# A change to a kernel

A Trainium2 kernel in raw Bass. Each change is traced through the code before it is run; then its result is given, and at the end why.

## The inputs

From the reference program:

~~~python
kernel_name = 'mk_xattn_ffn_d1_seqx_r8_42ee46'
~~~

The reference program's inputs, by name, type and shape:

~~~text
x: float32 [16, 100, 256]
ctx_2048: float32 [16, 1444, 256]
L0_xattn_Wq: float32 [256, 256]
L0_xattn_bq: float32 [256]
L0_xattn_Wkv: float32 [256, 512]
L0_xattn_bkv: float32 [512]
L0_xattn_Wp: float32 [256, 256]
L0_xattn_bp: float32 [256]
L0_ffn_Wr: float32 [256, 8]
L0_ffn_br: float32 [8]
L0_ffn_W1: float32 [256, 1024]
L0_ffn_b1: float32 [1024]
L0_ffn_W2: float32 [1024, 256]
L0_ffn_b2: float32 [256]
L0_ffn_A1: float32 [8, 16, 256]
L0_ffn_B1: float32 [8, 1024, 16]
L0_ffn_A2: float32 [8, 16, 1024]
L0_ffn_B2: float32 [8, 256, 16]
~~~

## The kernel

This version passes the check below. Parts that the changes do not touch are left out, as marked.

~~~python
from contextlib import ExitStack
import concourse.bass as bass
import numpy as np
from concourse import mybir
F32 = mybir.dt.float32
BF16 = mybir.dt.bfloat16
F16 = mybir.dt.float16
ALU = mybir.AluOpType
ACT = mybir.ActivationFunctionType
AX = mybir.AxisListType
RMAX = bass.bass_isa.ReduceOp.max
ds = bass.ds
P = 128
BATCH, SEQ, D = 16, 100, 256
H, HD = 16, 16
NQ = BATCH * SEQ
NK = 16 * 1444
E, R, FF = 8, 16, 1024
DC = D // P
FC = FF // P
LORA_SCALE = 2.0
EPS = 1e-5
QMAX = 127.0
PMAX = 255.0
SMIN = 1e-8
RNE = 12582912.0
INT_STEP = 2.0 ** -24
QT_TILES = 13
NQP = QT_TILES * P
XTILES = 16
TPS = 4
STEP = TPS * P
Q_STEPS = XTILES // TPS
K_STEPS = NK // STEP
STEPS = Q_STEPS + K_STEPS + 1
RING = 3
LOOP_AT = Q_STEPS + 1
LOOP_N = (STEPS - 1 - RING - LOOP_AT) // RING
BODIES = 12
CHUNKS = 2 * BODIES
CSTEP = 962
CSIZE = NK - (CHUNKS - 1) * CSTEP
CHALF = CSIZE // 2
JOBS = 2 * QT_TILES
BLOCKS, BODY_C = 4, 3
QB = NQ // BLOCKS
GROUPS, GT = 15, 4
BTILES = GROUPS * GT
TILES = BODY_C * BTILES + 1
LASTK = NK - P
DUP = BODY_C * BTILES * P - LASTK
YR = 5
LAG_SUM, LAG_PV = 2, 3
SINGLE = (2, 6, 10, 14)
JOBS_AT = [1 if s in SINGLE else 2 for s in range(GROUPS)]
REGION = BTILES * P
REGIONS = [(0, REGION), (REGION, REGION), (2 * REGION, NK - 2 * REGION)]
KROWS = ((0, 0), (16, 0), (32, 0), (48, 1), (64, 1), (80, 2))
QROWS = ((0, 0), (16, 1), (32, 2), (48, 0), (64, 1), (80, 0))
NROW = 6 * HD
MROW = NROW + 3
VCH = 20
VPARTS = GROUPS // 5
SLOTS_BLOCK = BODY_C * JOBS + 2
SLOTS_HEAD = BLOCKS * SLOTS_BLOCK + 2
assert sum(JOBS_AT) == JOBS and CSIZE % 2 == 0 and DUP == 64
assert Q_STEPS + 1 + RING * LOOP_N <= STEPS - 2
EPI_SLOT = 6
ITEMS = FC * E
BATCH_I = 8
AR, CR = 4, 16
R_STEPS = 8 + 2 * 9 + 1
class Step:
    def __init__(self, first, i=None):
        self.first, self.i = first, i
        self.n = first if i is None else first + RING * i
        self.r = first % RING
    def uses(self, since):
        u = (self.first - since) // RING + 1
        return u if self.i is None else u + self.i
    def __add__(self, k):
        return Step(self.first + k, self.i)
def prep_slots(eng, slot):
    for k in range(-1, LOOP_AT):
        slot(Step(k))
    with eng.Fori(0, LOOP_N) as i:
        for s in range(RING):
            slot(Step(LOOP_AT + s, i))
    for k in range(LOOP_AT + RING * LOOP_N, STEPS + 1):
        slot(Step(k))
def has(k, first=0):
    return k.i is not None or first <= k.first < STEPS
def build(nc, x, ctx, Wq, bq, Wkv, bkv, Wp, bp, Wr, br, W1, b1, W2, b2, A1, B1, A2, B2, out):
    stack = ExitStack()
    with stack:
        def sem(name):
            return stack.enter_context(nc.semaphore(name))
        def dram(name, shape, dt):
            return nc.dram_tensor(name, shape, dt, kind="Internal").ap()
        def tensors(st):
            return lambda name, shape, dt: st.enter_context(nc.sbuf_tensor(name, shape, dt))
        kT_d = dram("kT_parts", (3, D, NK), BF16)
        qT_d = dram("qT_parts", (3, D, XTILES * P), BF16)
        v32_d = dram("v_float", (TILES * P, D), F32)
        v_d = dram("v_int", (H * 9, P, VCH * HD), F16)
        vx_d = dram("v_int_last", (H, P, HD), F16)
        x_rows, ctx_rows = x.rearrange("b s d -> (b s) d"), ctx.rearrange("b s d -> (b s) d")
        psum = stack.enter_context(nc.psum_tensor("psum", [P, 8, 512], F32))
        sb = tensors(stack)
        identf = sb("identf", [P, P], F32)
        identb = sb("identb", [P, P], BF16)
        ones = sb("ones", [P, 1], F32)
        ones_x = sb("ones_x", [P, 1], F32)
        sel = sb("sel", [P, HD + 1], F32)
        vabs = sb("vabs", [P, D], F32)
        vscale = sb("vscale", [P, D], F32)
        vinv = sb("vinv", [P, D], F32)
        vmax = sb("vmax", [P, D], F32)
        O = sb("O", [SEQ, BLOCKS * H + 1, BLOCKS, HD], F32)
        with ExitStack() as st:
            sb = tensors(st)
            src = sb("src", [P, RING, TPS, D], F32)
            srcT = sb("srcT", [P, RING, DC, STEP], F32)
            kv = sb("kv", [P, RING, TPS, 2 * D], F32)
            kq = sb("kq", [P, RING, TPS * H, HD], F32)
            kscale = sb("kscale", [P, RING, TPS * H], F32)
# ... lines 127 to 135 left out
            xsq = sb("xsq", [P, QT_TILES, D], F32)
            stat = sb("stat", [P, 3, QT_TILES], F32)
        with ExitStack() as st:
            sb = tensors(st)
            K3 = sb("K3", [P, 2, NK], BF16)
            QT = sb("QT", [P, 3, NQP], BF16)
            mpart = sb("mpart", [P, QT_TILES, CHUNKS], F32)
            mx = sb("mx", [P, 3, QT_TILES], F32)
            m3 = sb("m3", [P, 3, QT_TILES], BF16)
            mT = sb("mT", [3 * QT_TILES, P], BF16)
            vwin = sb("vwin", [P, VPARTS, VCH, HD], F16)
            vxw = sb("vxw", [P, HD], F16)
            pv_s = sb("pv_s", [P, QB], F32)
# ... lines 149 to 210 left out
        src_turned, src_copied = sem("src_turned"), sem("src_copied")
        projected, biased = sem("projected"), sem("biased")
        abs_done, scale_done, inv_done, scaled, rounded_k, kprime = (
            sem("abs_done"), sem("scale_done"), sem("inv_done"), sem("scaled"), sem("rounded_k"), sem("kprime"))
        k_turned, part0, rest0, part1, part2 = sem("k_turned"), sem("part0"), sem("rest0"), sem("part1"), sem("part2")
        v_step_max, v_max = sem("v_step_max"), sem("v_max")
        k_stored = [sem(f"k_stored{r}") for r in range(RING)]
        v_stored = [sem(f"v_stored{r}") for r in range(RING)]
        v_absmax, v_scaled = sem("v_absmax"), sem("v_scaled")
        vin_in, vin_scaled, vo_ready, vo_stored = sem("vin_in"), sem("vin_scaled"), sem("vo_ready"), sem("vo_stored")
        vx_in, vx_scaled, vx_round, vx_zero, vx_stored = sem("vx_in"), sem("vx_scaled"), sem("vx_round"), sem("vx_zero"), sem("vx_stored")
        k_in = [sem(f"k_in{r}") for r in range(3)]
        q_in, m_in = sem("q_in"), sem("m_in")
        v_in = [sem(f"v_in{q}") for q in range(VPARTS)]
        vxw_in = sem("vxw_in")
        main_init, ones_ready, ring_init = sem("main_init"), sem("ones_ready"), sem("ring_init")
        s1_ready, s1_free = sem("s1_ready"), sem("s1_free")
        m_step, m3_ready, mt_copied = sem("m_step"), sem("m3_ready"), sem("mt_copied")
# ... lines 229 to 244 left out
        def wait_prep_stores(eng):
            for r in range(RING):
                last = Step(STEPS - 1 - (STEPS - 1 - r) % RING)
                eng.wait_ge(k_stored[r], 48 * last.uses(r))
                eng.wait_ge(v_stored[r], 16 * last.uses(Q_STEPS + (r - Q_STEPS) % RING))
        def kv_psum(j):
            return psum[:, 2 + j, :]
        ct_psum, kt_psum = psum[:, 0:2, :], psum[:, 6:8, :]
        def s1_buf(n):
            return psum[:, 2 * (n % 2):2 * (n % 2) + 2, :]
        def s2_bank(j):
            return psum[:, 4 + j % 2, 0:QB]
        PV, SUM = psum[:, 6, 0:QB], psum[:, 7, 0:QB]
        def block_of(h, b):
            return BLOCKS * h + b
        def groups_before(h, b, c):
            return BODY_C * GROUPS * block_of(h, b) + GROUPS * c
        def tiles_before(h, b, c):
            return TILES * block_of(h, b) + 1 + BTILES * c
        def body_of(h, b, c):
            return BODIES * h + BODY_C * b + c
        PRO_SLOTS = BODIES * JOBS + 2
        def s1_at(h, b, c, pass1):
            if pass1:
                return PRO_SLOTS + SLOTS_HEAD * h + SLOTS_BLOCK * b + JOBS * c
            return PRO_SLOTS + SLOTS_HEAD * (H - 1) + 2 * b
        def bodies(eng, body, head_start=lambda h, pass1: None):
            with eng.Fori(0, H - 1) as h:
                head_start(h, True)
                with eng.Fori(0, BLOCKS) as b:
                    body(h, b, 0, True)
                    with eng.Fori(1, BODY_C) as c:
                        body(h, b, c, True, later=True)
                body(h, None, None, True)
            head_start(H - 1, False)
            with eng.Fori(0, BLOCKS) as b:
                body(H - 1, b, 0, False)
                with eng.Fori(1, BODY_C) as c:
                    body(H - 1, b, c, False, later=True)
        FW = 16 * (10 + E + E * DC)
        T2 = psum[:, 4:6, 0:QB]
        def item(i):
            pair, e, f2 = i // (2 * E), i % (2 * E) // 2, i % 2
            return 2 * pair + f2, e, 2 * (pair % 2) + f2
# ... lines 289 to 395 left out
            def then(ins):
                nonlocal n
                n += 1
                ins.then_inc(r_step, 1)
                dve.wait_ge(r_step, n)
            def per_row(v):
                return v.unsqueeze(2).to_broadcast([SEQ, BATCH, E])
# ... lines 403 to 513 left out
            def t2_batch(b, k):
                pe.wait_ge(c_made, AR + ITEMS * b + BATCH_I * (k + 1))
                if k == 0:
                    pe.wait_ge(t2_copied, b)
                for f2 in range(2):
                    for g in range(4):
                        i = BATCH_I * k + 2 * g + f2
                        f, e, _ = item(i)
                        last = pe.matmul(psum[32 * g:32 * g + R, 4 + e // 4, 0:QB], a2T[:, f, e * R:(e + 1) * R],
                                         act_c[:, i % CR, :], start=(f == 0), stop=(f == FC - 1), skip_group_check=True)
                last.then_inc(t2_done_c, 1)
# ... lines 525 to 566 left out
        def _(sp):
# ... lines 568 to 574 left out
            def key_row(k):
                if k.i is None and k.first == STEPS - 1:
                    return NK - STEP
                return (k.n - Q_STEPS) * STEP
            def load(k):
                if not has(k, Q_STEPS):
                    return
                if k.i is not None or k.first >= Q_STEPS + RING:
                    sp.wait_ge(src_turned, k.n - RING + 1)
                sp.dma_start(src[:, k.r, :, :], ctx_rows[ds(key_row(k), STEP), :].rearrange("(t p) d -> p t d", p=P))\
                    .then_inc(src_in[k.r], 16)
            def store_v(k):
                if not has(k, Q_STEPS):
                    return
                sp.wait_ge(biased, TPS * (k.n + 1))
                if k.i is None and k.first == STEPS - 1:
                    sp.dma_start(v32_d[(TILES - 1) * P:TILES * P, :], kv[:, k.r, TPS - 1, D:2 * D])\
                        .then_inc(v_stored[k.r], 16)
                else:
                    sp.dma_start(v32_d[ds(key_row(k), STEP), :].rearrange("(t p) d -> p t d", p=P),
                                 kv[:, k.r, :, D:2 * D]).then_inc(v_stored[k.r], 16)
            def store_k(k):
                if not has(k):
                    return
                for i, made in enumerate((part0, part1, part2)):
                    sp.wait_ge(made, k.n + 1)
                    sp.sem_inc(sp_passed, 1)
                    new = 0
                    if k.i is None and k.first < Q_STEPS:
                        dst = qT_d[i, :, k.first * STEP:(k.first + 1) * STEP]
                    elif k.i is None and k.first == STEPS - 1:
                        new = STEP - NK % STEP
                        dst = kT_d[i, :, NK - STEP + new:NK]
                    else:
                        dst = kT_d[i, :, ds(key_row(k), STEP)]
                    sp.dma_start(dst.rearrange("(c p) n -> p c n", p=P), part[i][:, k.r, :, new:STEP])\
                        .then_inc(k_stored[k.r], 16)
            def slot(k):
                load(k + RING)
                store_v(k)
                store_k(k + -1)
            prep_slots(sp, slot)
            wait_prep_stores(sp)
            sp.wait_ge(k_turned, STEPS)
            sp.wait_ge(v_max, STEPS - Q_STEPS)
            def load_region(head, parity, r):
                at, size = REGIONS[r]
                for row, i in KROWS:
                    sp.dma_start(K3[row:row + HD, parity, at:at + size],
                                 kT_d[i, ds(head * HD, HD), at:at + size]).then_inc(k_in[r], 16)
            def load_q(head, ring):
                for row, i in QROWS:
                    sp.dma_start(QT[row:row + HD, ring, :], qT_d[i, ds(head * HD, HD), 0:NQP]).then_inc(q_in, 16)
            load_q(0, 0)
            for r in range(3):
                load_region(0, 0, r)
            sp.wait_ge(q_in, 96)
            load_q(1, 1)
            for r in range(3):
                sp.wait_ge(k_in[r], 96)
                load_region(1, 1, r)
            with sp.Fori(0, 9) as c:
                sp.wait_ge(vo_ready, c)
                sp.dma_start(vin[:], v32_d[ds(c * VCH * P, VCH * P), :].rearrange("(t p) d -> p t d", p=P))\
                    .then_inc(vin_in, 16)
                sp.wait_ge(vo_ready, c + 1)
                sp.dma_start(v_d.rearrange("(h c) p n -> c p h n", c=9)[ds(c, 1), :, :, :].rearrange("c p h n -> (c p) h n"),
                             vo[:].rearrange("p h t d -> p h (t d)")).then_inc(vo_stored, 16)
            sp.dma_start(vinx[:], v32_d[(TILES - 1) * P:TILES * P, :]).then_inc(vx_in, 16)
            sp.wait_ge(vx_zero, 1)
            sp.dma_start(vx_d.rearrange("h p d -> p h d"), vox[:]).then_inc(vx_stored, 16)
            sp.wait_ge(vx_stored, 16)
            sp.wait_ge(vo_stored, 16 * 9)
            for q in range(VPARTS):
                sp.dma_start(vwin[:, q, :, :].rearrange("p t d -> p (t d)"), v_d[q, :, :]).then_inc(v_in[q], 16)
            sp.dma_start(vxw[:], vx_d[0, :, :]).then_inc(vxw_in, 16)
            def next_values(h, b, c, last):
                carry = 0 if last else (BODY_C * b + c + 1) // BODIES
                for q in range(VPARTS):
                    sp.wait_ge(pv_done, YR + groups_before(h, b, c) + 5 * (q + 1))
                    sp.dma_start(vwin[:, q, :, :].rearrange("p t d -> p (t d)"),
                                 v_d[ds((h + carry) * 9 + 3 * ((c + 1) % BODY_C) + q, 1), :, :]
                                 .rearrange("a p n -> (a p) n")).then_inc(v_in[q], 16)
            def blocks(h, b, last, refill):
                head = (h if last else h + (b + 1) // BLOCKS)
                for c in range(BODY_C):
                    next_values(h, b, c, last)
                    if c == 0:
                        sp.wait_ge(pv_done_x, block_of(h, b) + 1)
                        sp.dma_start(vxw[:], vx_d[ds(head, 1), :, :].rearrange("a p n -> (a p) n"))\
                            .then_inc(vxw_in, 16)
                    if refill:
                        nxt = (h + 2) % H
                        load_region(nxt, h % 2, c)
            with sp.Fori(0, H - 1) as h:
                sp.wait_ge(q_in, 96 * (h + 2))
                load_q((h + 2) % H, (h + 2) % 3)
                with sp.Fori(0, BLOCKS - 1) as b:
                    blocks(h, b, False, False)
                blocks(h, BLOCKS - 1, False, True)
            with sp.Fori(0, BLOCKS) as b:
                blocks(H - 1, b, True, False)
            sp.wait_ge(s1_free, 2 + s1_at(H - 1, BLOCKS, 0, False) + 2)
            sp.dma_start(x1[:], x.rearrange("b s d -> s b d")).then_inc(x1_in, 16)
            sp.dma_start(wp[:], Wp.rearrange("(c p) n -> p c n", p=P)).then_inc(fw_in, 16)
            sp.dma_start(bp_r[:], bp.partition_broadcast(SEQ)).then_inc(fw_in, 16)
            sp.dma_start(wr[:], Wr.rearrange("(c p) n -> p c n", p=P)).then_inc(fw_in, 16)
            sp.dma_start(br_r[:], br.partition_broadcast(SEQ)).then_inc(fw_in, 16)
            sp.dma_start(w1[:], W1.rearrange("(c p) n -> p c n", p=P)).then_inc(fw_in, 16)
# ... lines 684 to 694 left out
            with sp.Fori(0, BLOCKS) as b:
                sp.wait_ge(block_done, b + 1)
                sp.dma_start(out.rearrange("b s d -> s b d")[:, ds(BLOCKS * b, BLOCKS), :], res[:]).then_inc(out_stored, 16)
            sp.wait_ge(out_stored, 16 * BLOCKS)
        @block.gpsimd
        def _(pool):
            pool.memset(identf[:], 0.0).then_inc(zeroed, 1)
            pool.memset(identb[:], 0.0).then_inc(zeroed, 1)
            pool.memset(sel[:], 0.0).then_inc(zeroed, 1)
            pool.memset(ones[:], INT_STEP).then_inc(zeroed, 1)
            pool.memset(ones_x[:], INT_STEP).then_inc(zeroed, 1)
            pool.memset(xn[:, QT_TILES:XTILES, :], 0.0).then_inc(zeroed, 1)
            pool.wait_ge(zeroed, 6)
            pool.memset(xn[NQ % P:P, QT_TILES - 1, :], 0.0).then_inc(zeroed, 1)
            pool.wait_ge(zeroed, 7)
            diag = dict(compare_op=ALU.not_equal, fill=1.0, base=0, pattern=[[-1, P]], channel_multiplier=1)
            pool.affine_select(out=identf[:], in_=identf[:], **diag).then_inc(ident_ready, 1)
            pool.affine_select(out=identb[:], in_=identb[:], **diag).then_inc(ident_ready, 1)
            for g in range(4):
                pool.affine_select(out=sel[:, 0:HD], in_=sel[:, 0:HD], compare_op=ALU.not_equal, fill=1.0,
                                   base=-32 * g, pattern=[[-1, HD]], channel_multiplier=1).then_inc(zeroed, 1)
                pool.wait_ge(zeroed, 8 + 2 * g)
                pool.affine_select(out=sel[:, HD:HD + 1], in_=sel[:, HD:HD + 1], compare_op=ALU.not_equal, fill=1.0,
                                   base=-32 * g, pattern=[[-1, 1]], channel_multiplier=1).then_inc(zeroed, 1)
                pool.wait_ge(zeroed, 9 + 2 * g)
            pool.memset(ones_x[0:DUP, :], 0.0).then_inc(ident_ready, 1)
            def slot(k):
                if has(k):
# ... lines 723 to 727 left out
                    for t in range(TPS):
                        last = pool.tensor_tensor(
                            out3[:, t, :, :], view[:, t, :, :],
                            kinv[:, k.r, t * H:(t + 1) * H].unsqueeze(2).to_broadcast([P, H, HD]), ALU.mult)
                    last.then_inc(scaled, 1)
                    pool.wait_ge(rounded_k, k.n + 1)
                    pool.tensor_tensor(kq[:, k.r, :, :], kq[:, k.r, :, :],
                                       kscale[:, k.r, :].unsqueeze(2).to_broadcast([P, TPS * H, HD]), ALU.mult)\
                        .then_inc(kprime, 1)
                j = k + -1
                if has(j):
                    pool.wait_ge(part1, j.n + 1)
                    if j.i is not None or j.first >= RING:
# ... lines 741 to 743 left out
            prep_slots(pool, slot)
            pool.wait_ge(v_max, STEPS - Q_STEPS)
            pool.partition_all_reduce(vabs[:], vmax[:], P, RMAX).then_inc(v_absmax, 1)
            pool.wait_ge(k_turned, STEPS)
            wait_prep_stores(pool)
            pool.wait_ge(v_scaled, 2)
# ... lines 750 to 753 left out
            pool.wait_ge(vx_in, 16)
            pool.tensor_tensor(vinx[:], vinx[:], vinv[:], ALU.mult).then_inc(vx_scaled, 1)
            pool.wait_ge(vx_round, 1)
            pool.memset(vox[0:DUP, :, :], 0.0).then_inc(vx_zero, 1)
            two_ones = float(np.array([0x3F803F80], np.uint32).view(np.float32)[0])
            for parity in range(2):
                pool.memset(K3[NROW:MROW, parity, :].bitcast(F32), two_ones).then_inc(ones_ready, 1)
            pool.wait_ge(vx_stored, 16)
            pool.wait_ge(vo_stored, 16 * 9)
# ... lines 763 to 783 left out
        def _(act):
# ... lines 785 to 788 left out
            act.mul(bq_r[:], bq_r[:], HD ** -0.5).then_inc(wq_scaled, 1)
            def slot(k):
                j = k + 1
                if has(j):
                    act.wait_ge(src_turned, j.n + 1)
                    if j.i is not None or j.first >= RING:
                        act.wait_ge(projected, TPS * (j.n - RING + 1))
                    act.activation(srcT[:, j.r, :, :], ct_psum, ACT.Copy).then_inc(src_copied, 1)
                j = k + -1
                if has(j):
                    act.wait_ge(k_turned, j.n + 1)
                    if j.i is not None or j.first >= RING:
                        act.wait_ge(k_stored[j.r], 48 * (j.uses(j.r) - 1))
                        act.wait_ge(part2, j.n - RING + 1)
                    act.activation(part[0][:, j.r, :, :], kt_psum, ACT.Copy).then_inc(part0, 1)
                    act.wait_ge(rest0, j.n + 1)
                    act.activation(part[1][:, j.r, :, :], rest[:, j.r, :, :], ACT.Copy).then_inc(part1, 1)
            prep_slots(act, slot)
            def mt_copy(head, at):
                act.wait_ge(s1_ready, at + 2)
                act.wait_ge(m_in, 16 * head)
                act.activation(mT[:], psum[0:3 * QT_TILES, 0, :].bitcast(BF16)[:, 0:P], ACT.Copy)\
                    .then_inc(mt_copied, 1)
                act.wait_ge(mt_copied, head + 1)
                act.sem_inc(s1_free, 2)
                act.dma_start(QT[NROW:MROW, head % 3, :].rearrange("r (t c) -> r t c", c=P), mT[:]).then_inc(m_in, 16)
            mt_copy(0, PRO_SLOTS - 2)
            act.wait_ge(vx_stored, 16)
# ... lines 817 to 820 left out
            act.wait_ge(table_ready, 1)
            def body(h, b, c, pass1, later=False):
                if b is None:
                    mt_copy(h + 1, s1_at(h, BLOCKS, 0, True))
# ... lines 825 to 851 left out
        def _(dve):
# ... lines 853 to 874 left out
            def slot(k):
                if has(k):
# ... lines 877 to 883 left out
                    for j in range(TPS):
                        dve.wait_ge(projected, TPS * k.n + j + 1)
                        dve.tensor_tensor(kv[:, k.r, j, 0:width], kv_psum(j)[:, 0:width], bias[:], ALU.add)\
                            .then_inc(biased, 1)
                    dve.wait_ge(biased, TPS * (k.n + 1))
                    dve.tensor_reduce(kinv[:, k.r, :].rearrange("p (t h) -> p t h", t=TPS),
                                      kv[:, k.r, :, 0:D].rearrange("p t (h d) -> p t h d", h=H), AX.X, ALU.max,
# ... lines 891 to 894 left out
                    dve.wait_ge(scale_done, k.n + 1)
                    dve.reciprocal(kinv[:, k.r, :], kscale[:, k.r, :]).then_inc(inv_done, 1)
                    if not query:
                        dve.wait_ge(v_max, k.n - Q_STEPS)
                        dve.tensor_reduce(vmax4[:], kv[:, k.r, :, D:2 * D].rearrange("p t d -> p d t"), AX.X,
                                          ALU.max, apply_absolute_value=True).then_inc(v_step_max, 1)
# ... lines 901 to 907 left out
                if has(k):
                    if not query:
                        dve.wait_ge(v_step_max, k.n - Q_STEPS + 1)
                        dve.tensor_tensor(vmax[:], vmax[:], vmax4[:], ALU.max).then_inc(v_max, 1)
                    dve.wait_ge(scaled, k.n + 1)
                    dve.tensor_scalar(kq[:, k.r, :, :], kq[:, k.r, :, :], RNE, -RNE, ALU.add, ALU.add)\
                        .then_inc(rounded_k, 1)
            prep_slots(dve, slot)
            dve.wait_ge(v_absmax, 1)
            dve.tensor_scalar(vscale[:], vabs[:], 1.0 / QMAX, SMIN, ALU.mult, ALU.max).then_inc(v_scaled, 1)
            dve.wait_ge(v_scaled, 1)
            dve.reciprocal(vinv[:], vscale[:]).then_inc(v_scaled, 1)
            dve.wait_ge(k_turned, STEPS)
            dve.memset(PV, 0.0).then_inc(main_init, 1)
            dve.memset(SUM, 1.0).then_inc(main_init, 1)
            wait_prep_stores(dve)
            def job(cp, t, j, at, n):
                dve.wait_ge(s1_ready, at + n + 1)
                dve.tensor_reduce(mpart[:, t, ds(2 * cp + j, 1)], s1_buf(n)[:, :, 0:CHALF], AX.XY, ALU.max)\
                    .then_inc(s1_free, 1)
            def maxima(head, at):
                dve.wait_ge(s1_free, 2 + at)
                steps = 5 * head
                dve.tensor_reduce(mx[:, 0, :], mpart[:], AX.X, ALU.max).then_inc(m_step, 1)
                dve.wait_ge(m_step, steps + 1)
                dve.tensor_scalar(mx[:, 1, :], mx[:, 0, :], -1.0, float(np.log(PMAX)), ALU.mult, ALU.add)\
                    .then_inc(m_step, 1)
                dve.wait_ge(m_step, steps + 2)
                dve.wait_ge(mt_copied, head)
                dve.tensor_copy(m3[:, 0, :], mx[:, 1, :]).then_inc(m_step, 1)
                dve.wait_ge(m_step, steps + 3)
                dve.tensor_tensor(mx[:, 2, :], mx[:, 1, :], m3[:, 0, :], ALU.subtract).then_inc(m_step, 1)
                dve.wait_ge(m_step, steps + 4)
                dve.tensor_copy(m3[:, 1, :], mx[:, 2, :]).then_inc(m_step, 1)
                dve.wait_ge(m_step, steps + 5)
                dve.tensor_tensor(m3[:, 2, :], mx[:, 2, :], m3[:, 1, :], ALU.subtract).then_inc(m3_ready, 1)
            with dve.Fori(0, 9) as cp:
                for n in range(JOBS):
                    job(cp, n % QT_TILES, n // QT_TILES, JOBS * cp, n)
                dve.wait_ge(vin_scaled, cp + 1)
                dve.wait_ge(vo_stored, 16 * cp)
                dve.tensor_scalar(vo[:].rearrange("p h t d -> p t h d"), vin[:].rearrange("p t (h d) -> p t h d", h=H),
                                  RNE, -RNE, ALU.add, ALU.add).then_inc(vo_ready, 1)
            dve.wait_ge(vx_scaled, 1)
            dve.tensor_scalar(vox[:].rearrange("p h d -> p (h d)"), vinx[:], RNE, -RNE, ALU.add, ALU.add)\
# ... lines 953 to 957 left out
            def outputs(B, at, n):
                dve.wait_ge(s1_ready, at + n + 2)
                view = s1_buf(n)[0:SEQ, 0, 0:32 * BLOCKS].rearrange("p (s k) -> p s k", k=32)
                dve.reciprocal(rsum[:], view[:, :, HD]).then_inc(rsum_done, 1)
                dve.wait_ge(rsum_done, B + 1)
                dve.tensor_tensor(O[:, ds(B, 1), :, :].rearrange("p a s d -> p (a s) d"), view[:, :, 0:HD],
                                  rsum[:].unsqueeze(2).to_broadcast([SEQ, BLOCKS, HD]), ALU.mult).then_inc(s1_free, 2)
            def body(h, b, c, pass1, later=False):
                if b is None:
                    maxima(h + 1, s1_at(h, BLOCKS, 0, True))
# ... lines 968 to 986 left out
        def _(pe):
# ... lines 988 to 992 left out
            def slot(k):
# ... lines 994 to 1005 left out
                if has(k):
                    query = k.i is None and k.first < Q_STEPS
                    width = D if query else 2 * D
                    pe.wait_ge(src_copied, k.n + 1)
                    for t in range(TPS):
                        if k.i is not None or k.first >= 1:
                            pe.wait_ge(biased, TPS * (k.n - 1) + t + 1)
                        for c in range(DC):
                            w = wq[:, c, :] if query else wkv[:, c, :]
# ... lines 1015 to 1022 left out
                    for c in range(DC):
                        for t in range(TPS):
                            rows = kq[:, j.r, t * H + c * H // DC:t * H + (c + 1) * H // DC, :].rearrange("p h d -> p (h d)")
                            last = pe.transpose(kt_psum[:, c, t * P:(t + 1) * P], rows, identf[:])
                    last.then_inc(k_turned, 1)
            prep_slots(pe, slot)
            def job(head, cp, t, j, at, n):
                pe.wait_ge(s1_free, at + n + 1)
                for k in range(2):
                    last = pe.matmul(s1_buf(n)[:, k, 0:CHALF], QT[0:NROW, head % 3, t * P:(t + 1) * P],
                                     K3[0:NROW, head % 2, ds((2 * cp + j) * CSTEP + k * CHALF, CHALF)],
                                     start=True, stop=True)
                last.then_inc(s1_ready, 1)
            def maxima(head, at):
                pe.wait_ge(m3_ready, head + 1)
                pe.wait_ge(s1_free, at + 2)
                pe.transpose(psum[0:3 * QT_TILES, 0, :].bitcast(BF16)[:, 0:P], m3[:].rearrange("p a t -> p (a t)"),
                             identb[:]).then_inc(s1_ready, 2)
            pe.wait_ge(main_init, 2)
            pe.wait_ge(q_in, 96)
            pe.wait_ge(k_in[0], 96)
            pe.wait_ge(k_in[1], 96)
            pe.wait_ge(k_in[2], 96)
            pe.wait_ge(src_copied, STEPS)
            pe.wait_ge(biased, TPS * STEPS)
            pe.wait_ge(rest0, STEPS)
            pe.sem_inc(s1_free, 2)
            pe.sem_inc(exp_done, 2)
            pe.sem_inc(summed, YR - LAG_SUM)
            pe.sem_inc(rounded_y, YR)
            pe.sem_inc(pv_done, YR - LAG_PV)
            with pe.Fori(0, BODIES) as cp:
                for n in range(JOBS):
                    job(0, cp, n % QT_TILES, n // QT_TILES, JOBS * cp, n)
            maxima(0, PRO_SLOTS - 2)
            pe.wait_ge(ones_ready, 2)
            pe.wait_ge(ring_init, 2)
            pe.wait_ge(v_in[VPARTS - 1], 16)
            def turn_out(B, at, n):
                pe.wait_ge(evicted, 2 * (B + 1))
                pe.wait_ge(s1_free, at + n + 1)
                for s in range(BLOCKS):
                    pe.matmul(s1_buf(n)[0:SEQ, 0, 32 * s:32 * s + HD], pv_s[:, s * SEQ:(s + 1) * SEQ], sel[:, 0:HD],
                              start=True, stop=True, skip_group_check=True)
                    last = pe.matmul(s1_buf(n)[0:SEQ, 0, 32 * s + HD:32 * s + HD + 1], sum_s[:, s * SEQ:(s + 1) * SEQ],
                                     sel[:, HD:HD + 1], start=True, stop=True, skip_group_check=True)
                last.then_inc(s1_ready, 2)
            def sum_group(T, g, start):
                if g >= 0:
                    pe.wait_ge(exp_done, 2 + T + GT * (g + 1))
                for j in range(GT):
                    last = pe.matmul(SUM[32 * j:32 * j + 1, :], ones[:], y[:, g % YR, j, :],
                                     start=(start and j > 0), stop=True, skip_group_check=True)
                last.then_inc(summed, 1)
            def value_group(before, g, start):
                if g >= 0 and g % 5 == 0:
                    pe.wait_ge(v_in[g // 5], 16 * (before + 1))
                pe.wait_ge(rounded_y, YR + g + 1 + GROUPS * before)
                for j in range(GT):
                    last = pe.matmul(PV[32 * j:32 * j + HD, :], vwin[:, g % GROUPS // 5, GT * (g % 5) + j, :],
                                     xh[:, g % YR, j, :],
                                     start=(start and j > 0), stop=True, skip_group_check=True)
                last.then_inc(pv_done, 1)
            def body(h, b, c, pass1, later=False):
# ... lines 1087 to 1092 left out
                T = tiles_before(h, b, c)
                queries = QT[0:MROW, h % 3, ds(b * QB, QB)]
                done = extra = 0
                def score_tile(s, j):
                    if s < GROUPS:
                        t = GT * s + j
                        pe.wait_ge(exp_done, T + t + 1)
                        pe.matmul(s2_bank(j), K3[0:MROW, h % 2, ds(c * REGION + t * P, P)], queries,
                                  start=True, stop=True).then_inc(s2_ready, 1)
                def next_jobs(count):
                    nonlocal done
                    for _ in range(count if pass1 else 0):
                        job(h + 1, BODY_C * b + c, done % QT_TILES, done // QT_TILES, at, done + extra)
                        done += 1
                for s in range(GROUPS):
                    if s == GROUPS // 2 and pass1 and not later:
                        pe.wait_ge(k_in[1], 96 * (h + 2))
                        pe.wait_ge(k_in[2], 96 * (h + 2))
                    if s == 0 and not later:
                        pe.wait_ge(exp_done, T + 1)
                        pe.matmul(s2_bank(1), K3[0:MROW, h % 2, LASTK:NK], queries, start=True, stop=True)\
                            .then_inc(s2_ready, 1)
                    score_tile(s, 0)
                    g = s - LAG_SUM
# ... lines 1117 to 1141 left out
                    next_jobs(JOBS_AT[s] - 1)
                    if not later and s == EPI_SLOT:
                        turn_out(block_of(h, b), at, done)
                        extra = 2
            def head_start(h, pass1):
                pe.wait_ge(m_in, 16 * (h + 1))
                pe.wait_ge(k_in[1], 96 * (h + 1))
                pe.wait_ge(k_in[2], 96 * (h + 1))
                if pass1:
                    pe.wait_ge(q_in, 96 * (h + 2))
                    pe.wait_ge(k_in[0], 96 * (h + 2))
                else:
                    pe.wait_ge(k_in[0], 96 * (h + 1))
                pe.sem_inc(pe_passed, 1)
            bodies(pe, body, head_start)
            pe.wait_ge(exp_done, 2 + tiles_before(H, 0, 0) - 1)
            for g in range(-LAG_SUM, 0):
                sum_group(0, g, False)
            for g in range(-LAG_PV, 0):
# ... lines 1161 to 1163 left out
_INS = ['x', 'ctx_2048', 'L0_xattn_Wq', 'L0_xattn_bq', 'L0_xattn_Wkv', 'L0_xattn_bkv', 'L0_xattn_Wp', 'L0_xattn_bp',
        'L0_ffn_Wr', 'L0_ffn_br', 'L0_ffn_W1', 'L0_ffn_b1', 'L0_ffn_W2', 'L0_ffn_b2', 'L0_ffn_A1', 'L0_ffn_B1',
        'L0_ffn_A2', 'L0_ffn_B2']
_OUTS = [((16, 100, 256), 'float32')]
def kernel(**inputs):
# ... lines 1169 to 1174 left out
    for name in _INS:
        a = _np.ascontiguousarray(inputs[name])
        arrays[f"in_{name}_dram"] = a
        args.append(nc.dram_tensor(f"in_{name}_dram", a.shape, _mybir.dt.from_np(a.dtype), kind="ExternalInput").ap())
    for i, (shape, dtype) in enumerate(_OUTS):
        dt = _mybir.dt.from_np(_np.dtype(dtype))
        args.append(nc.dram_tensor(f"out_{i}_dram", shape, dt, kind="ExternalOutput").ap())
# ... lines 1182 to 1186 left out
~~~

## The check

Each version is built for the chip and then run in the instruction-level simulator with its race detector on. The run must end, and the outputs must be finite and agree with the reference within bounds. A version can fail by a data race, a semaphore race, a deadlock, NaN or inf, wrong values, a read of memory that it has not written, or a refusal by the build. The simulator fills memory that was never written with NaN and refuses most reads of bytes that still belong to an earlier tile.

## Change 1, to the kernel above

~~~diff
--- before.py
+++ after.py
@@ -59,6 +59,9 @@
 QROWS = ((0, 0), (16, 1), (32, 2), (48, 0), (64, 1), (80, 0))
 NROW = 6 * HD
 MROW = NROW + 3
+SROWS = (0, 16, 32, 64, 80, 96)
+HALVES = ((0, 48), (64, 112))
+QS_PARTS = ((0, 7), (7, QT_TILES))
 VCH = 20
 VPARTS = GROUPS // 5
 SLOTS_BLOCK = BODY_C * JOBS + 2
@@ -101,6 +104,7 @@
             return lambda name, shape, dt: st.enter_context(nc.sbuf_tensor(name, shape, dt))
         kT_d = dram("kT_parts", (3, D, NK), BF16)
         qT_d = dram("qT_parts", (3, D, XTILES * P), BF16)
+        qi_d = dram("q_int", (D, NQP), BF16)
         v32_d = dram("v_float", (TILES * P, D), F32)
         v_d = dram("v_int", (H * 9, P, VCH * HD), F16)
         vx_d = dram("v_int_last", (H, P, HD), F16)
@@ -116,6 +120,9 @@
         vscale = sb("vscale", [P, D], F32)
         vinv = sb("vinv", [P, D], F32)
         vmax = sb("vmax", [P, D], F32)
+        qint = sb("qint", [P, QT_TILES, D], BF16)
+        qintT = sb("qintT", [P, DC, NQP], BF16)
+        qstep = sb("qstep", [P, H, XTILES], F32)
         O = sb("O", [SEQ, BLOCKS * H + 1, BLOCKS, HD], F32)
         with ExitStack() as st:
             sb = tensors(st)
@@ -139,6 +146,8 @@
             sb = tensors(st)
             K3 = sb("K3", [P, 2, NK], BF16)
             QT = sb("QT", [P, 3, NQP], BF16)
+            QS = sb("QS", [P, NQP], BF16)
+            K1 = sb("K1", [P, 2, 512], BF16)
             mpart = sb("mpart", [P, QT_TILES, CHUNKS], F32)
             mx = sb("mx", [P, 3, QT_TILES], F32)
             m3 = sb("m3", [P, 3, QT_TILES], BF16)
@@ -219,6 +228,9 @@
         v_absmax, v_scaled = sem("v_absmax"), sem("v_scaled")
         vin_in, vin_scaled, vo_ready, vo_stored = sem("vin_in"), sem("vin_scaled"), sem("vo_ready"), sem("vo_stored")
         vx_in, vx_scaled, vx_round, vx_zero, vx_stored = sem("vx_in"), sem("vx_scaled"), sem("vx_round"), sem("vx_zero"), sem("vx_stored")
+        qi_kept, qs_kept, qi_turned, qi_copied, qi_stored = (
+            sem("qi_kept"), sem("qs_kept"), sem("qi_turned"), sem("qi_copied"), sem("qi_stored"))
+        k1_in, qs_in = [sem(f"k1_in{j}") for j in range(2)], [sem(f"qs_in{j}") for j in range(2)]
         k_in = [sem(f"k_in{r}") for r in range(3)]
         q_in, m_in = sem("q_in"), sem("m_in")
         v_in = [sem(f"v_in{q}") for q in range(VPARTS)]
@@ -250,6 +262,8 @@
         def kv_psum(j):
             return psum[:, 2 + j, :]
         ct_psum, kt_psum = psum[:, 0:2, :], psum[:, 6:8, :]
+        def qi_psum(c):
+            return psum[:, 2 * c:2 * c + 2, :].rearrange("p a n -> p (a n)").bitcast(BF16)
         def s1_buf(n):
             return psum[:, 2 * (n % 2):2 * (n % 2) + 2, :]
         def s2_bank(j):
@@ -614,7 +628,10 @@
                 store_v(k)
                 store_k(k + -1)
             prep_slots(sp, slot)
+            sp.wait_ge(qi_copied, DC)
+            sp.dma_start(qi_d.rearrange("(c p) n -> p c n", p=P), qintT[:]).then_inc(qi_stored, 16)
             wait_prep_stores(sp)
+            sp.wait_ge(qi_stored, 16)
             sp.wait_ge(k_turned, STEPS)
             sp.wait_ge(v_max, STEPS - Q_STEPS)
             def load_region(head, parity, r):
@@ -625,6 +642,21 @@
             def load_q(head, ring):
                 for row, i in QROWS:
                     sp.dma_start(QT[row:row + HD, ring, :], qT_d[i, ds(head * HD, HD), 0:NQP]).then_inc(q_in, 16)
+            def load_qs(head, piece):
+                first, end = QS_PARTS[piece]
+                for row in SROWS:
+                    sp.dma_start(QS[row:row + HD, first * P:end * P], qi_d[ds(head * HD, HD), first * P:end * P])\
+                        .then_inc(qs_in[piece], 16)
+            def load_k1(head, cp, j):
+                for k, (top, end) in enumerate(HALVES):
+                    keys = ds((2 * cp + j) * CSTEP + k * CHALF, CHALF)
+                    sp.dma_start(K1[top:end, j, 0:CHALF], kT_d[:, ds(head * HD, HD), keys]).then_inc(k1_in[j], 16)
+            def after_job(slot):
+                sp.wait_ge(s1_ready, slot + 1)
+            for piece in range(2):
+                load_qs(0, piece)
+            for j in range(2):
+                load_k1(0, 0, j)
             load_q(0, 0)
             for r in range(3):
                 load_region(0, 0, r)
@@ -637,20 +669,48 @@
                 sp.wait_ge(vo_ready, c)
                 sp.dma_start(vin[:], v32_d[ds(c * VCH * P, VCH * P), :].rearrange("(t p) d -> p t d", p=P))\
                     .then_inc(vin_in, 16)
+                after_job(JOBS * c + QT_TILES - 1)
+                load_k1(0, c + 1, 0)
+                after_job(JOBS * c + JOBS - 1)
+                load_k1(0, c + 1, 1)
                 sp.wait_ge(vo_ready, c + 1)
                 sp.dma_start(v_d.rearrange("(h c) p n -> c p h n", c=9)[ds(c, 1), :, :, :].rearrange("c p h n -> (c p) h n"),
                              vo[:].rearrange("p h t d -> p h (t d)")).then_inc(vo_stored, 16)
             sp.dma_start(vinx[:], v32_d[(TILES - 1) * P:TILES * P, :]).then_inc(vx_in, 16)
             sp.wait_ge(vx_zero, 1)
             sp.dma_start(vx_d.rearrange("h p d -> p h d"), vox[:]).then_inc(vx_stored, 16)
+            for c in range(9, BODIES):
+                after_job(JOBS * c + QT_TILES - 1)
+                load_k1((c + 1) // BODIES, (c + 1) % BODIES, 0)
+                if c == BODIES - 1:
+                    after_job(JOBS * c + QT_TILES + QS_PARTS[0][1] - 1)
+                    load_qs(1, 0)
+                after_job(JOBS * c + JOBS - 1)
+                load_k1((c + 1) // BODIES, (c + 1) % BODIES, 1)
+                if c == BODIES - 1:
+                    load_qs(1, 1)
             sp.wait_ge(vx_stored, 16)
             sp.wait_ge(vo_stored, 16 * 9)
             for q in range(VPARTS):
                 sp.dma_start(vwin[:, q, :, :].rearrange("p t d -> p (t d)"), v_d[q, :, :]).then_inc(v_in[q], 16)
             sp.dma_start(vxw[:], vx_d[0, :, :]).then_inc(vxw_in, 16)
-            def next_values(h, b, c, last):
+            def next_values(h, b, c, last, head_end):
                 carry = 0 if last else (BODY_C * b + c + 1) // BODIES
+                base = s1_at(h, b, c, True) + 2
+                nxt = BODY_C * b + c + 1
+                head = h + 1 + nxt // BODIES
                 for q in range(VPARTS):
+                    if not last and q == 0:
+                        after_job(base + QT_TILES - 1)
+                        load_k1(head % H, nxt % BODIES, 0)
+                    if not last and q == 1 and head_end:
+                        after_job(base + QT_TILES + QS_PARTS[0][1] - 1)
+                        load_qs((h + 2) % H, 0)
+                    if not last and q == 2:
+                        after_job(base + JOBS - 1)
+                        load_k1(head % H, nxt % BODIES, 1)
+                        if head_end:
+                            load_qs((h + 2) % H, 1)
                     sp.wait_ge(pv_done, YR + groups_before(h, b, c) + 5 * (q + 1))
                     sp.dma_start(vwin[:, q, :, :].rearrange("p t d -> p (t d)"),
                                  v_d[ds((h + carry) * 9 + 3 * ((c + 1) % BODY_C) + q, 1), :, :]
@@ -658,7 +718,7 @@
             def blocks(h, b, last, refill):
                 head = (h if last else h + (b + 1) // BLOCKS)
                 for c in range(BODY_C):
-                    next_values(h, b, c, last)
+                    next_values(h, b, c, last, refill and c == BODY_C - 1)
                     if c == 0:
                         sp.wait_ge(pv_done_x, block_of(h, b) + 1)
                         sp.dma_start(vxw[:], vx_d[ds(head, 1), :, :].rearrange("a p n -> (a p) n"))\
@@ -731,6 +791,8 @@
                             kinv[:, k.r, t * H:(t + 1) * H].unsqueeze(2).to_broadcast([P, H, HD]), ALU.mult)
                     last.then_inc(scaled, 1)
                     pool.wait_ge(rounded_k, k.n + 1)
+                    if k.i is None and k.first < Q_STEPS:
+                        pool.wait_ge(qi_kept, k.first + 1)
                     pool.tensor_tensor(kq[:, k.r, :, :], kq[:, k.r, :, :],
                                        kscale[:, k.r, :].unsqueeze(2).to_broadcast([P, TPS * H, HD]), ALU.mult)\
                         .then_inc(kprime, 1)
@@ -804,6 +866,9 @@
                     act.wait_ge(rest0, j.n + 1)
                     act.activation(part[1][:, j.r, :, :], rest[:, j.r, :, :], ACT.Copy).then_inc(part1, 1)
             prep_slots(act, slot)
+            act.wait_ge(qi_turned, 1)
+            for c in range(DC):
+                act.activation(qintT[:, c, :], qi_psum(c)[:, 0:NQP], ACT.Copy).then_inc(qi_copied, 1)
             def mt_copy(head, at):
                 act.wait_ge(s1_ready, at + 2)
                 act.wait_ge(m_in, 16 * head)
@@ -912,6 +977,14 @@
                     dve.wait_ge(scaled, k.n + 1)
                     dve.tensor_scalar(kq[:, k.r, :, :], kq[:, k.r, :, :], RNE, -RNE, ALU.add, ALU.add)\
                         .then_inc(rounded_k, 1)
+                    if query:
+                        dve.tensor_scalar(qstep[:, :, TPS * k.first:TPS * (k.first + 1)],
+                                          kscale[:, k.r, :].rearrange("p (t h) -> p h t", t=TPS), -1.0, None, ALU.mult)\
+                            .then_inc(qs_kept, 1)
+                        n = min(TPS, QT_TILES - TPS * k.first)
+                        dve.wait_ge(rounded_k, k.n + 1)
+                        dve.tensor_copy(qint[:, TPS * k.first:TPS * k.first + n, :].rearrange("p t d -> p (t d)"),
+                                        kq[:, k.r, 0:n * H, :].rearrange("p h d -> p (h d)")).then_inc(qi_kept, 1)
             prep_slots(dve, slot)
             dve.wait_ge(v_absmax, 1)
             dve.tensor_scalar(vscale[:], vabs[:], 1.0 / QMAX, SMIN, ALU.mult, ALU.max).then_inc(v_scaled, 1)
@@ -927,19 +1000,21 @@
                     .then_inc(s1_free, 1)
             def maxima(head, at):
                 dve.wait_ge(s1_free, 2 + at)
-                steps = 5 * head
+                steps = 6 * head
                 dve.tensor_reduce(mx[:, 0, :], mpart[:], AX.X, ALU.max).then_inc(m_step, 1)
                 dve.wait_ge(m_step, steps + 1)
-                dve.tensor_scalar(mx[:, 1, :], mx[:, 0, :], -1.0, float(np.log(PMAX)), ALU.mult, ALU.add)\
-                    .then_inc(m_step, 1)
+                dve.tensor_tensor(mx[:, 2, :], mx[:, 0, :],
+                                  qstep[:, ds(head, 1), 0:QT_TILES].rearrange("p a t -> p (a t)"), ALU.mult).then_inc(m_step, 1)
                 dve.wait_ge(m_step, steps + 2)
+                dve.tensor_scalar(mx[:, 1, :], mx[:, 2, :], float(np.log(PMAX)), None, ALU.add).then_inc(m_step, 1)
+                dve.wait_ge(m_step, steps + 3)
                 dve.wait_ge(mt_copied, head)
                 dve.tensor_copy(m3[:, 0, :], mx[:, 1, :]).then_inc(m_step, 1)
-                dve.wait_ge(m_step, steps + 3)
+                dve.wait_ge(m_step, steps + 4)
                 dve.tensor_tensor(mx[:, 2, :], mx[:, 1, :], m3[:, 0, :], ALU.subtract).then_inc(m_step, 1)
-                dve.wait_ge(m_step, steps + 4)
+                dve.wait_ge(m_step, steps + 5)
                 dve.tensor_copy(m3[:, 1, :], mx[:, 2, :]).then_inc(m_step, 1)
-                dve.wait_ge(m_step, steps + 5)
+                dve.wait_ge(m_step, steps + 6)
                 dve.tensor_tensor(m3[:, 2, :], mx[:, 2, :], m3[:, 1, :], ALU.subtract).then_inc(m3_ready, 1)
             with dve.Fori(0, 9) as cp:
                 for n in range(JOBS):
@@ -1026,11 +1101,23 @@
                             last = pe.transpose(kt_psum[:, c, t * P:(t + 1) * P], rows, identf[:])
                     last.then_inc(k_turned, 1)
             prep_slots(pe, slot)
-            def job(head, cp, t, j, at, n):
+            pe.wait_ge(src_copied, STEPS)
+            pe.wait_ge(biased, TPS * STEPS)
+            pe.wait_ge(qi_kept, Q_STEPS)
+            for c in range(DC):
+                for t in range(QT_TILES):
+                    last = pe.transpose(qi_psum(c)[:, t * P:(t + 1) * P], qint[:, t, c * P:(c + 1) * P], identb[:])
+            last.then_inc(qi_turned, 1)
+            def job(head, cp, t, j, at, n, first=False):
+                if t == 0:
+                    pe.wait_ge(k1_in[j], 32 * (BODIES * head + cp + 1))
+                for piece in range(2):
+                    if first and j == 0 and t == QS_PARTS[piece][0]:
+                        pe.wait_ge(qs_in[piece], 96 * (head + 1))
                 pe.wait_ge(s1_free, at + n + 1)
                 for k in range(2):
-                    last = pe.matmul(s1_buf(n)[:, k, 0:CHALF], QT[0:NROW, head % 3, t * P:(t + 1) * P],
-                                     K3[0:NROW, head % 2, ds((2 * cp + j) * CSTEP + k * CHALF, CHALF)],
+                    top, end = HALVES[k]
+                    last = pe.matmul(s1_buf(n)[:, k, 0:CHALF], QS[top:end, t * P:(t + 1) * P], K1[top:end, j, 0:CHALF],
                                      start=True, stop=True)
                 last.then_inc(s1_ready, 1)
             def maxima(head, at):
@@ -1039,10 +1126,6 @@
                 pe.transpose(psum[0:3 * QT_TILES, 0, :].bitcast(BF16)[:, 0:P], m3[:].rearrange("p a t -> p (a t)"),
                              identb[:]).then_inc(s1_ready, 2)
             pe.wait_ge(main_init, 2)
-            pe.wait_ge(q_in, 96)
-            pe.wait_ge(k_in[0], 96)
-            pe.wait_ge(k_in[1], 96)
-            pe.wait_ge(k_in[2], 96)
             pe.wait_ge(src_copied, STEPS)
             pe.wait_ge(biased, TPS * STEPS)
             pe.wait_ge(rest0, STEPS)
@@ -1053,7 +1136,7 @@
             pe.sem_inc(pv_done, YR - LAG_PV)
             with pe.Fori(0, BODIES) as cp:
                 for n in range(JOBS):
-                    job(0, cp, n % QT_TILES, n // QT_TILES, JOBS * cp, n)
+                    job(0, cp, n % QT_TILES, n // QT_TILES, JOBS * cp, n, first=True)
             maxima(0, PRO_SLOTS - 2)
             pe.wait_ge(ones_ready, 2)
             pe.wait_ge(ring_init, 2)
@@ -1102,12 +1185,9 @@
                 def next_jobs(count):
                     nonlocal done
                     for _ in range(count if pass1 else 0):
-                        job(h + 1, BODY_C * b + c, done % QT_TILES, done // QT_TILES, at, done + extra)
+                        job(h + 1, BODY_C * b + c, done % QT_TILES, done // QT_TILES, at, done + extra, not later)
                         done += 1
                 for s in range(GROUPS):
-                    if s == GROUPS // 2 and pass1 and not later:
-                        pe.wait_ge(k_in[1], 96 * (h + 2))
-                        pe.wait_ge(k_in[2], 96 * (h + 2))
                     if s == 0 and not later:
                         pe.wait_ge(exp_done, T + 1)
                         pe.matmul(s2_bank(1), K3[0:MROW, h % 2, LASTK:NK], queries, start=True, stop=True)\
@@ -1145,13 +1225,9 @@
                         extra = 2
             def head_start(h, pass1):
                 pe.wait_ge(m_in, 16 * (h + 1))
-                pe.wait_ge(k_in[1], 96 * (h + 1))
-                pe.wait_ge(k_in[2], 96 * (h + 1))
-                if pass1:
-                    pe.wait_ge(q_in, 96 * (h + 2))
-                    pe.wait_ge(k_in[0], 96 * (h + 2))
-                else:
-                    pe.wait_ge(k_in[0], 96 * (h + 1))
+                pe.wait_ge(q_in, 96 * (h + 1))
+                for r in range(3):
+                    pe.wait_ge(k_in[r], 96 * (h + 1))
                 pe.sem_inc(pe_passed, 1)
             bodies(pe, body, head_start)
             pe.wait_ge(exp_done, 2 + tiles_before(H, 0, 0) - 1)
~~~

### Trace

1. Hunks in order.
 - Constants: `SROWS`, `HALVES`, `QS_PARTS`.
 - DRAM `qi_d`; persistent `qint`, `qintT`, `qstep`; main-phase `QS`, `K1`.
 - Semaphores `qi_*`, `qs_kept`, `k1_in[2]`, `qs_in[2]`; view `qi_psum(c)` on banks 0-3.
 - SP: store `qi_d`; add `load_qs`, `load_k1`, `after_job`; refill K1 and QS in the prologue and in `next_values`.
 - Pool: a `qi_kept` wait before kq is rescaled. ACT: `qintT` copies.
 - DVE: `qstep`, `qint`; `maxima` goes from five to six steps.
 - PE: transposes of `qint`; `job` reads QS and K1; the waits on `q_in` and `k_in` before the prologue, in the body and in `head_start` are removed or lowered.

2. Space. Persistent growth is 6656 + 6656 + 1024 = 14336 bytes, and main-phase growth is 3328 + 2048 = 5376 bytes per partition. The total cannot be formed, since lines 149 to 210 are left out.

3. `qint` and `qstep`. For `k.first` 0, 1, 2, 3, `n = min(TPS, QT_TILES - TPS * k.first)` is 4, 4, 4, 1, so all 13 tiles are written; `qstep` gets 16. Can Pool rescale kq before `qint` copies it? `pool.wait_ge(qi_kept, k.first + 1)` stands in front of that multiply. `qs_kept` has no waiter; is the later read of `qstep` ordered? The `qint` copy behind it on DVE raises `qi_kept`, PE waits for 4, and `s1_ready` returns to DVE before `maxima`. Values within 127 are exact in BF16.

4. Transposes. `qi_psum(c)` holds 2048 BF16 in two banks; 13 × 128 = 1664 are used, and each 256-byte piece stays within a bank. The PSUM page of the Trainium skill says that a transpose of 2-byte elements lands correctly for unit step and even, word-aligned runs, which holds here. Banks 0-3 had earlier readers ACT and DVE; `pe.wait_ge(src_copied, STEPS)` and `pe.wait_ge(biased, TPS * STEPS)` precede the transposes. Job 0 then writes banks 0 and 1: it waits for `qs_in[0]` at 96, whose DMAs SP issued only after `sp.wait_ge(qi_copied, DC)`, so ACT has finished reading.

5. Matmul operands. Keys come as `kT_d[:, ds(head * HD, HD), keys]`, 3 × 16 × 489 into 48 rows of 489. The ranks differ, as they do in the `mT` DMA (39 × 128 into 3 × 13 × 128), so element order gives part-major rows. QS repeats the head's 16 rows three times at 0, 16, 32 and again at 64, 80, 96. The contraction is therefore qint times the sum of the three key parts. Starts 0 and 64 are legal row tiles, and `s1_buf(n)[:, k, 0:CHALF]` gives the two row tiles different banks, as the skill's PSUM page requires.

6. `maxima`. The increments of `m_step` are reduce, multiply, add, copy, subtract, copy: six, matching `steps = 6 * head` and waits +1 to +6. `mx[:, 2, :]` becomes −scale × max, then log(255) is added. The arithmetic agrees with the old form.

7. K1 in the prologue. Job 12 of body c takes slot 26c + 12; `after_job(JOBS * c + QT_TILES - 1)` waits for 26c + 13, so half 0 is free. Half 1 is freed at 26c + 26. Counts: two DMAs of 16 make 32 per load, and `32 * (BODIES * head + cp + 1)` is 32 for the first, 384 for cp = 11, 416 for head 1. SP loads for c + 1 in loop 0..8 and then in 9..11. No cycle appears: `vo_ready` c + 1 needs jobs of body c, whose K1 is already issued.

8. K1 in the body. In body c = 0, 12 jobs are done by s = 6, then `turn_out` raises `s1_ready` by 2, so job 12 has slot at + 14. `base` is at + 2, and `base + QT_TILES - 1` is at + 14. Agreed. `load_k1` for half 1 comes at q = 2, before the last `pv_done` wait, so job 13 of the next body is not starved. QS piece 0 is free after job 13 + 6, which `after_job(base + QT_TILES + QS_PARTS[0][1] - 1)` names.

9. Removed waits, `q_in`. PE now waits for `96 * (h + 1)`. SP does `sp.wait_ge(q_in, 96 * (h + 2))` before the next `load_q`, so the semaphore passes each multiple before more increments are issued. This wait remains unambiguous.

10. Removed waits, `k_in`. The issues on `k_in[0]` are: head 0 (to 96); then, after `sp.wait_ge(k_in[r], 96)`, head 1 (to 192); then, in block 3 of head 0, `load_region(nxt, h % 2, c)` for head 2 (to 288). Who observes 192 before the head 2 DMAs are issued? Formerly PE did, by `pe.wait_ge(k_in[0], 96 * (h + 2))` in `head_start(0)` and the two waits at `s == GROUPS // 2`. SP learned of it through `pv_done`.

11. With the change, `head_start(0)` waits for only 96 on all three. During head 0 PE reads K3 parity 0, and jobs read K1. SP, before refill, waits on `pv_done`, `s1_ready` and `pv_done_x`; whether one of these implies that head 1's loads landed is not traced here. If none does, head 2's six increments of 16 may mix with head 1's on the same `k_in[r]`. Then `head_start(1)` would wait for 192, which head 0's 96 plus any 96 from the two sets could meet.

12. Does issuing from one queue order them? The DMA page of the Trainium skill says that completion is not FIFO per issuing engine, and that two in-flight DMAs sharing one semaphore can fill each other's count. No. Could another engine's wait close it? The printed Pool, ACT and DVE lines never wait on `k_in`. Parts of body, slot and the Pool and ACT code are left out, so an unseen wait is not excluded. The middle trip h = 7 repeats the pattern: wait 768, while head 9 is issued with head 8's 864 not yet waited for on `k_in`.

13. Last trip. At h = 14, b = 3 the K1 and QS refills wrap to head 0 and nobody in the printed lines waits for them. Whether later buffers alias those bytes lies in left-out lines, and it would come long after step 11.

14. Weighing. The new data path agrees in counts, shapes, banks and arithmetic. The finding is the refill of `k_in[r]` with the previous set no longer awaited, first possible at the refill in block 3 of head 0 and the wait of `head_start(1)`. The loads would normally land long before, so values would probably be right, but the ordering is not proven by any printed wait on `k_in`. The forecast is a semaphore race on `k_in`, ahead of the possible end-of-kernel data race.

Verdict before the run: it fails with a semaphore race (chance of passing: 27 in 100).

### Result

The version failed with a semaphore race.

~~~text
SemaphoreRace: The program ends on core 0 but no engine of the core is ordered after these semaphore increments. Wait for each on core 0 before the program ends (a plain Pool drain also waits for Pool's own DMAs):
  semaphore $153 k1_in0: SP (I-1062) (incremented it to 6160), SP (I-1067) (incremented it to 6176)
  semaphore $154 k1_in1: SP (I-1108) (incremented it to 6160), SP (I-1113) (incremented it to 6176)
~~~

## Trying a fix

Step 13 found it: the refills of the last trip wrap to head 0 unawaited. PE's last K1 wait is 32 × 192 = 6144; each `k1_in` gets one load more, its two DMAs reaching the message's 6160 and 6176. `qs_in` repeats the slip: 1632 against 1536.

~~~diff
--- before.py
+++ after.py
@@ -735,4 +735,7 @@
             with sp.Fori(0, BLOCKS) as b:
                 blocks(H - 1, b, True, False)
+            for j in range(2):
+                sp.wait_ge(k1_in[j], 32 * (BODIES * H + 1))
+                sp.wait_ge(qs_in[j], 96 * (H + 1))
             sp.wait_ge(s1_free, 2 + s1_at(H - 1, BLOCKS, 0, False) + 2)
             sp.dma_start(x1[:], x.rearrange("b s d -> s b d")).then_inc(x1_in, 16)
~~~

SP now waits for the exact final counts, 6176 and 1632, before it loads `x1` and the weights, so the wrapped K1 and QS loads have landed before the end and before later buffers. All these DMAs are issued earlier on SP and depend on nothing after the wait, so no deadlock arises. The `k_in` concern of step 11 was not reported; it and the left-out lines are the remaining risk. Chance of passing: 88 in 100.

The patched version passed the check.

The run confirms that the waits for the final K1 counts clear the reported error; the patched version was not run on a chip. The patch cures the fault and keeps the whole change. The message names only `k1_in0` and `k1_in1`. That the last `qs_in` loads go unawaited comes from the count alone. The `qs_in` line was never run alone, so its need is not proven. The wrapped `load_q` and `load_region` of the last trip also have no printed wait for their final counts; a left-out line may hold one.

## Why change 1 failed

The rule comes from the message: some engine must be ordered after each of these DMA increments before the program ends. SP is such an engine once it waits for the final count, since that count needs every load. Before the change the lines had no K1 or QS loads: the jobs read `K3` and `QT`.

A whole head of work follows the wrapped loads, so on a chip they have likely landed; harm there is unclear.

The trace in hindsight. The outcome was reached by a wrong cause: step 14's "semaphore race on `k_in`". Step 13 held the deciding fact, but set it aside as a matter of aliased buffers: "long after step 11". The count of 193 loads against 192 awaited was never made.

The patched version keeps the lowered `k_in` waits of steps 10 to 12 and passed, so the check does not object to them. Whether other waits order them was not traced; on a chip the DMA page's warning about shared semaphores leaves that doubt open. Step 8 rests on the left-out definition of `at`.

To carry over. When a change adds prefetch loads that wrap past the last use, count the increments of each semaphore against the largest value any engine waits for: by its message, this check wants some engine ordered after every such increment before the program ends, and a wait for the last value gives that order.
